# A change to a kernel

A Trainium2 kernel in raw Bass. Each change is traced through the code before it is run; then its result is given, and at the end why.

## The inputs

From the reference program:

~~~python
kernel_name = 'mk_conv_attn_hybrid_d4_conv_nchw128_r4_6cc230'
~~~

The reference program's inputs, by name, type and shape:

~~~text
x: float32 [32, 32, 16, 16]
L0_conv_g: float32 [32]
L0_conv_w_qkv: float32 [384, 32]
L0_conv_mem_kv: float32 [2, 4, 32, 4]
L0_conv_w_out: float32 [32, 128]
L0_conv_b_out: float32 [32]
L1_conv_weight_comp: float32 [32, 169]
L1_conv_kpe: float32 [1, 1, 51, 51]
L2_attn_v_matrix: float32 [4, 8, 1, 32, 32]
L2_attn_q_matrix: float32 [4, 8, 1, 32, 32]
L2_ffn_router_w: float32 [32, 8]
L2_ffn_router_b: float32 [8]
L2_ffn_expert_w: float32 [8, 32, 32]
L2_ffn_expert_b: float32 [8, 32]
L3_attn_Wq: float32 [32, 32]
L3_attn_bq: float32 [32]
L3_attn_Wk: float32 [32, 32]
L3_attn_bk: float32 [32]
L3_attn_Wv: float32 [32, 32]
L3_attn_bv: float32 [32]
L3_attn_Wu: float32 [32, 64]
L3_attn_bu: float32 [64]
L3_attn_pos_w: float32 [1023]
L3_attn_ln_gamma: float32 [64]
L3_attn_ln_beta: float32 [64]
L3_attn_Wf: float32 [64, 32]
L3_attn_bf: float32 [32]
L3_ffn_ffn_w1: float32 [33, 19, 32, 128]
L3_ffn_ffn_b1: float32 [33, 19, 128]
L3_ffn_ffn_w2: float32 [33, 19, 128, 32]
L3_ffn_ffn_b2: float32 [33, 19, 32]
L3_ffn_wq: float32 [33, 19, 32, 32]
L3_ffn_wk: float32 [33, 19, 32, 32]
L3_ffn_wv: float32 [33, 19, 32, 32]
L3_ffn_wo: float32 [33, 19, 32, 32]
L3_ffn_attn_mask: bool [33, 19]
L3_ffn_ffn_mask: bool [33, 19]
~~~

## The kernel

This version passes the check below. Parts that the changes do not touch are left out, as marked.

~~~python
# ... lines 1 to 4 stand in the diff
BF16 = mybir.dt.bfloat16
I32 = mybir.dt.int32
ALU = mybir.AluOpType
ACT = mybir.ActivationFunctionType
AXX = mybir.AxisListType.X
B, C, H, W = 32, 32, 16, 16
N = H * W
J, G = 4, 8
S = N // 128
COLS = G * N
CH = 512
NCH = COLS // CH
HEADS, DH = 4, 32
MEM = 4
KS, CONV_P = 51, 13
R = H - 1
# ... lines 21 to 23 left out
LAYERS, ZHEADS = 4, 8
# ... lines 25 to 30 stand in the diff
def normalise_tokens(nc, m, sem, name, parts, outs, eps, mean_w, gamma=None):
    n = len(parts)
    mean_ready = sem(name + "_mean_ready")
    centred = sem(name + "_centred")
    squared = sem(name + "_squared")
# ... lines 36 to 41 stand in the diff
    def ch(t, k):
        return t[:, k * CH:(k + 1) * CH]
    with nc.Block() as block:
        @block.tensor
        def _(pe):
            for k in range(NCH):
                for i in range(n):
                    mm = pe.matmul(ps[:, k, :], mean_w[:, :], ch(parts[i], k), start=(i == 0), stop=(i == n - 1))
# ... lines 50 to 84 stand in the diff
    inv = sem(name + "_inv")
    done = sem(name + "_done")
    with nc.Block() as block:
# ... lines 88 to 93 stand in the diff
                dve.bn_aggr(m.bag[:, 2 * g:2 * g + 2], m.bst[:, 6 * g:6 * g + 6]).then_inc(moments, 1)
            dve.wait_ge(std, 1)
            dve.reciprocal(m.inv8[:, :], m.std8[:, :]).then_inc(inv, 1)
            dve.wait_ge(inv, 1)
            for g in range(G):
                c = slice(g * N, (g + 1) * N)
                dve.tensor_scalar(dst[:, c], src[:, c], m.bag[:, 2 * g:2 * g + 1], m.inv8[:, g:g + 1],
                                  ALU.subtract, ALU.mult).then_inc(done, 1)
        @block.scalar
# ... lines 103 to 108 stand in the diff
    ek, ekt, vt, qt, qf = m.r0, m.r1, m.r2, m.r3, m.r0
    xn = m.tmpA
    squared = sem("la_squared")
# ... lines 112 to 117 stand in the diff
    knegmax_ready = sem("la_knegmax_ready")
# ... lines 119 to 154 left out
    with nc.Block() as block:
        @block.tensor
# ... lines 157 to 164 stand in the diff
                j, g = unit(u)
                rows = slice(32 * j, 32 * j + 32)
# ... lines 167 to 177 left out
            def transposes(w):
                p, u = divmod(w, UN)
                j, g = unit(u)
                if p == 0:
# ... lines 182 to 184 left out
                    src, ready = ek, kt_ready
# ... lines 186 to 240 left out
        def _(dve):
# ... lines 242 to 260 stand in the diff
                j, g = unit(u)
# ... lines 262 to 269 left out
            dve.tensor_tensor(m.em[:, :].rearrange("p (b m) -> p b m", m=MEM),
                              m.memk[:, None, :].broadcast_to([128, B, MEM]),
                              m.knegmax[:, :, None].broadcast_to([128, B, MEM]), ALU.add).then_inc(memshift_done, 1)
# ... lines 273 to 314 left out
            dve.tensor_tensor(m.w2[:, :, :], ps[:, 4:6, :].rearrange("p a (b c) -> p (a b) c", c=C),
                              m.ksum[:, :, None].broadcast_to([128, B, C]), ALU.mult).then_inc(w2_scaled, 1)
            for k in range(NCH):
                c = slice(k * CH, (k + 1) * CH)
                dve.wait_ge(out_ready, k + 1)
                dve.scalar_tensor_tensor(m.x[:, c], ps[:, k, :], m.bout[:, 0:1], m.x[:, c],
                                         ALU.add, ALU.add).then_inc(added, 1)
        @block.scalar
        def _(act):
# ... lines 324 to 332 stand in the diff
                ready, dst, done = (kt_ready, ekt, kt_copied) if p == 0 else (qt_ready, qf, qt_copied)
# ... lines 334 to 348 left out
            for u in range(UN):
# ... lines 350 to 354 left out
                if u == 6:
                    act.wait_ge(memt_ready, 1)
                    act.activation(m.emt[:, :], ps[:, 4, 0:128], ACT.Copy).then_inc(memt_copied, 1)
# ... lines 358 to 366 left out
        @block.gpsimd
# ... lines 368 to 374 stand in the diff
    yt_ready = sem("cv_zt_ready")
    yt_copied = sem("cv_zt_copied")
    classes = sem("cv_classes")
    stored = sem("cv_stored")
    loaded = sem("cv_loaded")
    t_ready = sem("cv_t_ready")
    t_copied_a = sem("cv_t_copied_a")
# ... lines 382 to 387 stand in the diff
    out_loaded = sem("cv_out_loaded")
    added = sem("cv_added")
    NT = H * S
    with nc.Block() as block:
        @block.sync
        def _(sp):
            sp.wait_ge(classes, CLASSES)
            sp.dma_start(m.scratch_w, m.wclass[:, :, :]).then_inc(stored, 16)
            sp.wait_ge(stored, 16)
            for half, dst in enumerate((m.bl, m.br)):
                for q in range(8):
# ... lines 399 to 404 stand in the diff
                    dst = m.scratch_x.rearrange("b (ci cc) n -> cc b ci n", cc=4)[cc]
                    sp.dma_start(dst[:, 4 * h:4 * h + 4, :], m.co[32 * cc:32 * cc + 32, 4 * h:4 * h + 4, :])\
                        .then_inc(out_stored, 16)
            sp.wait_ge(out_stored, 8 * 16)
# ... lines 409 to 412 left out
        def _(pool):
            wc = m.wcomp[:, :].rearrange("c (a b) -> c a b", a=CONV_P)
            for q, (lo, hi) in enumerate(CLASS_SPANS):
                n = hi - lo + 1
                pool.tensor_copy(m.wclass[:, :, R - hi:R - lo + 1],
                                 wc[:, CLASS0:CLASS0 + CLASSES, CLASS0 + q:CLASS0 + q + 1]
                                 .broadcast_to([C, CLASSES, n])).then_inc(classes, 1)
        @block.tensor
        def _(pe):
            for q in range(NCH):
                for i in range(4):
# ... lines 424 to 432 stand in the diff
                if w < 4:
# ... lines 434 to 436 left out
                onehot, weights = ((m.ol, m.bl), (m.orr, m.br))[s]
                pe.matmul(ps[:, w % 4, :], onehot[:, (R - y) * W:(R - y + 8) * W],
# ... lines 439 to 446 stand in the diff
                    for s in range(S):
# ... lines 448 to 453 left out
        def _(act):
# ... lines 455 to 459 left out
            for w in range(0, NT, 2):
                y, s = divmod(w, S)
                act.wait_ge(t_ready, w + 1)
                act.activation(T[:, s, y, :], ps[:, w % 4, :], ACT.Copy).then_inc(t_copied_a, 1)
            for ci in range(C // 4):
                act.wait_ge(out_ready, ci + 1)
                act.activation(m.co[:, ci, :], ps[:, (4 + ci) % 8, 0:N],
# ... lines 467 to 479 stand in the diff
                dve.tensor_tensor(m.x[:, c], m.x[:, c], m.tmpB[:, c], ALU.add).then_inc(added, 1)
def linear_transformer(nc, m, sem):
    ps = m.ps
# ... lines 483 to 613 left out
    ps = m.ps
# ... lines 615 to 671 left out
            def step(ins):
                nonlocal n
                ins.then_inc(steps, 1)
                n += 1
                dve.wait_ge(steps, n)
# ... lines 677 to 723 left out
        def _(act):
            act.wait_ge(steps, 16)
            act.activation(m.lg[:, :], m.lg[:, :], ACT.Exp).then_inc(exp_done, 1)
            gt_ps = ps[:, 1:3, :].rearrange("p a n -> p (a n)").bitcast(BF16)
            for h in range(2):
                act.wait_ge(gt_ready, h + 1)
                act.activation(m.gt[:, h * 1024:(h + 1) * 1024], gt_ps[:, h * 1024:(h + 1) * 1024],
                               ACT.Copy).then_inc(gt_copied, 1)
        @block.gpsimd
        def _(pool):
            pool.memset(m.gparts[:, :, 3, :], 0.0).then_inc(parts_made, 1)
def squared_attention(nc, m, sem):
    ps = m.ps
# ... lines 737 to 746 left out
    sel_made = sem("sa_sel_made")
# ... lines 748 to 772 left out
    def diagonal(u):
        return m.att[:, u % SLOTS, :, :].rearrange("p k (d n) -> p k d n", n=128)[:, :, 0::2, :]
    with nc.Block() as block:
        @block.sync
        def _(sp):
            sp.dma_start(m.selqk32[:, :], m.d_selqk).then_inc(sel_loaded, 16)
            for x in range(2):
                for p in range(NPART):
                    if p == 0:
                        sp.wait_ge(cast_done, NCH * (x + 1))
                    else:
                        sp.wait_ge(split, NCH * (3 * x + 2) if p == 1 else 3 * NCH * (x + 1))
                    for j in range(J):
                        sp.dma_start(m.qkstack[32 * p:32 * p + 32, x, j, :],
                                     m.qkparts[32 * j:32 * j + 32, x, p, :]).then_inc(stacked, 16)
        @block.tensor
        def _(pe):
# ... lines 790 to 801 left out
            for g in range(G):
                for s in range(S):
                    mm = pe.matmul(ps[:, 4 + g // 2, (g % 2) * N:(g % 2) * N + N],
                                   vtok[:, (2 * g + s) * 128:(2 * g + s + 1) * 128], m.relt[:, s, :],
# ... lines 806 to 812 stand in the diff
                    pe.wait_ge(arranged[x], (w - 4) // 2 + 1)
                pe.matmul(ps[:, w % 4, :], m.selqk[0:32 * NPART, x, hp, :],
                          m.qkstack[0:32 * NPART, x, j, k * CH:(k + 1) * CH],
                          start=True, stop=True).then_inc(arranged_ready, 1)
            def scores(u):
# ... lines 818 to 824 left out
                for s in range(S):
                    for k in range(2):
                        rows = slice(64 * k, 64 * k + 64)
# ... lines 828 to 901 left out
        def _(act):
            for x in range(2):
                for k in range(NCH):
                    c = slice(k * CH, (k + 1) * CH)
                    act.wait_ge(projected, NCH * x + k + 1)
                    act.activation(exact[x][:, c], ps[:, NCH * x + k, :], ACT.Silu,
                                   bias=m.bqk[:, x:x + 1]).then_inc(silu_done, 1)
# ... lines 909 to 917 left out
            def silu(u):
# ... lines 919 to 921 left out
                act.activation(a, a, ACT.Silu, scale=1.0 / AHD).then_inc(act_done, 1)
# ... lines 923 to 928 left out
            silu(NU - 2)
# ... lines 930 to 935 stand in the diff
            pool.wait_ge(v_done, NCH)
# ... lines 937 to 941 left out
            for u in range(1, NU, 2):
                pool.wait_ge(causal_done, u + 1)
                pool.tensor_tensor(diagonal(u), diagonal(u), diagonal(u), ALU.mult).then_inc(diag_squared[1], 1)
    gamma = [(m.gam[:, i:i + 1], m.bet[:, i:i + 1]) for i in range(2)]
    normalise_tokens(nc, m, sem, "sa_norm", [m.sa, m.pa], [m.sa, m.pa], EPS_A, m.blkmean64, gamma)
# ... lines 947 to 953 left out
        def _(pe):
            for i in range(2):
                for k in range(NCH):
                    pe.matmul(ps[:, 4 * i + k, :], m.wubd[:, i, :], z[:, k * CH:(k + 1) * CH],
                              start=True, stop=True).then_inc(u_ready, 1)
            for k in range(NCH):
                pe.wait_ge(gated, NCH + k + 1)
                for i, part in enumerate((m.sa, m.pa)):
                    mm = pe.matmul(ps[:, k, :], m.wfbd[:, i, :], part[:, k * CH:(k + 1) * CH],
                                   start=(i == 0), stop=(i == 1))
                mm.then_inc(f_ready, 1)
# ... lines 965 to 981 left out
        def _(act):
            for k in range(NCH):
                act.wait_ge(f_ready, k + 1)
                act.activation(m.tmpB[:, k * CH:(k + 1) * CH], ps[:, k, :], ACT.Relu,
                               bias=m.bf[:, 0:1]).then_inc(relu_done, 1)
def routed_blocks(nc, m, sem):
    ps = m.ps
# ... lines 989 to 996 left out
    loaded = sem("rb_loaded")
# ... lines 998 to 1232 left out
                def step(ins):
                    nonlocal n
                    ins.then_inc(ctl, 1)
                    n += 1
                    dve.wait_ge(ctl, n)
# ... lines 1238 to 1326 left out
    with nc.Block() as block:
        @block.vector
        def _(dve):
            for k in range(NCH):
                c = slice(k * CH, (k + 1) * CH)
                dve.tensor_tensor(m.x[:, c], m.x[:, c], h[:, c], ALU.add).then_inc(added, 1)
        @block.sync
        def _(sp):
# ... lines 1335 to 1345 stand in the diff
    m.ps = ctx.enter_context(nc.psum_tensor("ps", [128, 8, CH], F32))
    R_ = sb("R", [128, 4 * B * N])
    P_ = sb("P", [128, 2 * COLS])
# ... lines 1349 to 1352 left out
    m.tmpB, m.rstd = Q_[:, 0:COLS], Q_[:, COLS:2 * COLS]
    def view(at, names, dims, dt=F32, base=R_):
        size = 1
        for d in dims:
            size *= d
        t = base[:, at:at + (size // 2 if dt == BF16 else size)]
        if dt != F32:
            t = t.bitcast(dt)
        if len(dims) == 1:
            return t
        letters = "abcde"[:len(dims)]
        kw = {letters[i]: dims[i] for i in range(1, len(dims))}
        return t.rearrange(f"p ({' '.join(letters)}) -> p {' '.join(letters)}", **kw)
    r = B * N
    m.r0, m.r1, m.r2, m.r3 = (view(i * r, "", [B, N]) for i in range(4))
    m.memv_b = view(0, "", [B, 128], base=P_)
    m.ct = view(0, "", [B, 128], base=Q_)
# ... lines 1370 to 1375 stand in the diff
    m.abd = view(at, "", [G, 128]); at += G * 128
    m.pmat = view(at, "", [G, ZHEADS * 32]); at += G * ZHEADS * 32
    m.amat = view(at, "", [G, 32]); at += G * 32
    m.wt = view(at, "", [G, 32]); at += G * 32
    m.rmat = view(at, "", [G, 32]); at += G * 32
    at = 3 * r + COLS + 1024
    m.ewbd = view(at, "", [E, 128])
    m.sele = view(3 * r + 4608 + COLS, "", [E, 128], BF16)
    at = 0
# ... lines 1385 to 1397 left out
    m.selqk = view(COLS, "", [2, 2, 128], BF16, base=P_)
    m.selqk32 = view(COLS + 256, "", [2 * 2 * 128], base=P_)[0:96]
    m.att = view(3 * r, "", [6, 2, 3 * 128])
    m.sa = view(3 * r + 3 * 1536, "", [COLS])
    m.pa = P_[:, 0:COLS]
# ... lines 1403 to 1434 stand in the diff
    m.std8 = sb("std8", [128, G])
    m.inv8 = sb("inv8", [128, G])
    m.kmax = sb("kmax", [128, B])
# ... lines 1438 to 1625 stand in the diff
        def stage(run, *args):
            sems = []
            with ExitStack() as own:
                def sem(name):
                    sems.append(own.enter_context(nc.semaphore(name)))
                    return sems[-1]
                run(nc, m, sem, *args)
                with nc.Block() as block:
                    @block.gpsimd
                    def _(pool):
                        for s in sems:
                            pool.sem_clear(s)
        place(nc, m, ctx)
        m.scratch_w = nc.dram_tensor("scratch_w", [C, CLASSES, 2 * R + 1], F32, kind="Internal").ap()
        m.scratch_x = nc.dram_tensor("scratch_x", [B, C, N], F32, kind="Internal").ap()
# ... lines 1641 to 1652 stand in the diff
        stage(mixture_of_experts)
# ... lines 1654 to 1657 left out
def constants():
# ... lines 1659 to 1672 left out
# ... lines 1673 to 1678 stand in the diff
# ... lines 1679 to 1685 left out
    for name, first, lo in (("ol", 0, -R), ("orr", 1, -R + 8)):
# ... lines 1687 to 1693 left out
def kernel(**inputs):
    import numpy as np
    import concourse.bacc as bacc
# ... lines 1697 to 1736 stand in the diff
    for k, v in arrays.items():
# ... lines 1738 to 1742 left out
~~~

## The check

Each version is built for the chip and then run in the instruction-level simulator with its race detector on. The run must end, and the outputs must be finite and agree with the reference within bounds. A version can fail by a data race, a semaphore race, a deadlock, NaN or inf, wrong values, a read of memory that it has not written, or a refusal by the build. The simulator fills memory that was never written with NaN and refuses most reads of bytes that still belong to an earlier tile. The race detector takes semaphore waits and drains, with what follows from them, as order. Queue order serves between TensorE's matmuls and transposes, except in the row-tile case below; on another engine it does not order a compute instruction's write after an earlier compute instruction's read, whatever the distance. It also counts as data races, when nothing orders them, two engines on one PSUM bank and 32-partition quadrant, reads included; two matmuls from different row tiles of one tiling mode into one bank and quadrant; and two Pool instructions in which different Q7 cores both read or both write the same 16 partitions, the cores being counted from each operand's start partition. A wait on an engine's compute instruction covers its earlier compute instructions. Most reads of SBUF or PSUM bytes last written under another tensor's name are refused, padding included.

## Change 1, to the kernel above

~~~diff
--- before.py
+++ after.py
@@ -1,4 +1,5 @@
 import concourse.bass as bass
+import numpy as np
 from concourse import mybir
 from contextlib import ExitStack
 F32 = mybir.dt.float32
@@ -25,6 +26,8 @@
 E = 8
 AH, AHD = 4, 8
 NB, NOPS, HID = 33, 19, 128
+EARLY = 128 + 2 * 23 * W + 384 + C + MEM + 128 + B + 2 + CONV_P ** 2
+LASTING = 3 * 128 + AH * 32 + 32 + E + J + B + E + 2 * C + 9 + 7 * 128 + J * E + NOPS + NB
 EPS_GN, EPS_T, EPS_A = 1e-5, 1e-5, 1e-3
 class Mem:
     pass
@@ -36,6 +39,7 @@
     var_ready = sem(name + "_var_ready")
     std_ready = sem(name + "_std_ready")
     inverted = sem(name + "_inverted")
+    spread = sem(name + "_spread")
     scaled = sem(name + "_scaled")
     ps = m.ps
     sq = [m.tmpA, m.tmpB]
@@ -50,35 +54,45 @@
                 mm.then_inc(mean_ready, 1)
             for k in range(NCH):
                 pe.wait_ge(squared, n * (k + 1))
-                for i in range(n):
-                    mm = pe.matmul(ps[:, NCH + k, :], mean_w[:, :], ch(sq[i], k), start=(i == 0), stop=(i == n - 1))
-                mm.then_inc(var_ready, 1)
+                for g in (2 * k, 2 * k + 1):
+                    for i in range(n):
+                        mm = pe.matmul(ps[0:B, NCH, 0:N], m.gather[:, g, :], sq[i][:, g * N:(g + 1) * N],
+                                       start=(g == 0 and i == 0), stop=(g == G - 1 and i == n - 1))
+            mm.then_inc(var_ready, 1)
+            pe.wait_ge(inverted, 1)
+            for g in range(G):
+                pe.matmul(ps[:, g // 2, (g % 2) * N:(g % 2) * N + N], m.scatter[:, g, :], m.rstd[0:B, 0:N],
+                          start=True, stop=True).then_inc(spread, 1)
         @block.vector
         def _(dve):
             for k in range(NCH):
                 dve.wait_ge(mean_ready, k + 1)
                 for i in range(n):
                     dve.tensor_tensor(ch(outs[i], k), ch(parts[i], k), ps[:, k, :], ALU.subtract).then_inc(centred, 1)
-            for k in range(NCH):
-                dve.wait_ge(std_ready, k + 1)
-                dve.reciprocal(m.rstd[:, k * CH:(k + 1) * CH], ps[:, k, :]).then_inc(inverted, 1)
-                dve.wait_ge(inverted, k + 1)
+            dve.wait_ge(std_ready, 1)
+            dve.reciprocal(m.rstd[0:B, 0:N], m.rstd[0:B, N:2 * N]).then_inc(inverted, 1)
+            for k in range(NCH):
+                dve.wait_ge(spread, 2 * (k + 1))
                 for i in range(n):
                     o = ch(outs[i], k)
-                    dve.tensor_tensor(o, o, m.rstd[:, k * CH:(k + 1) * CH], ALU.mult).then_inc(scaled, 1)
-                    if gamma:
-                        dve.wait_ge(scaled, 2 * (n * k + i) + 1)
-                        dve.tensor_scalar(o, o, gamma[i][0], gamma[i][1], ALU.mult, ALU.add).then_inc(scaled, 1)
+                    dve.tensor_tensor(o, o, ps[:, k, :], ALU.mult).then_inc(scaled, 1)
         @block.scalar
         def _(act):
             for k in range(NCH):
                 for i in range(n):
                     act.wait_ge(centred, n * k + i + 1)
                     act.activation(ch(sq[i], k), ch(outs[i], k), ACT.Square).then_inc(squared, 1)
-            for k in range(NCH):
-                act.wait_ge(var_ready, k + 1)
-                act.activation(ps[:, k, :], ps[:, NCH + k, :], ACT.Sqrt, bias=eps).then_inc(std_ready, 1)
-def instance_norm(nc, m, sem, name, src, dst):
+            act.wait_ge(var_ready, 1)
+            act.activation(m.rstd[0:B, N:2 * N], ps[0:B, NCH, 0:N], ACT.Sqrt, bias=eps,
+                           scale=1.0 / (C * n)).then_inc(std_ready, 1)
+            if gamma:
+                for k in range(NCH):
+                    for i in range(n):
+                        o = ch(outs[i], k)
+                        act.wait_ge(scaled, n * k + i + 1)
+                        act.activation(o, o, ACT.Identity, bias=gamma[i][1], scale=gamma[i][0])\
+                            .then_inc(centred, 1)
+def instance_norm(nc, m, sem, name, src, dst, src_loaded, beside):
     stats = sem(name + "_stats")
     moments = sem(name + "_moments")
     std = sem(name + "_std")
@@ -88,6 +102,8 @@
         @block.vector
         def _(dve):
             for g in range(G):
+                if src_loaded and g % 2 == 0:
+                    dve.wait_ge(src_loaded[g // 2], 16)
                 dve.bn_stats(m.bst[:, 6 * g:6 * g + 6], src[:, g * N:(g + 1) * N]).then_inc(stats, 1)
             for g in range(G):
                 dve.wait_ge(stats, g + 1)
@@ -103,6 +119,9 @@
         def _(act):
             act.wait_ge(moments, G)
             act.activation(m.std8[:, :], m.bag[:, 1:2 * G:2], ACT.Sqrt, bias=m.eps[:, 0:1]).then_inc(std, 1)
+        @block.sync
+        def _(sp):
+            beside(sp)
 def linear_attention(nc, m, sem):
     ps = m.ps
     UN = G // 2 * J
@@ -112,6 +131,7 @@
     norm2_ready = sem("la_norm2_ready")
     norm_ready = sem("la_norm_ready")
     inv_ready = sem("la_inv_ready")
+    spread = sem("la_spread")
     xn_ready = sem("la_xn_ready")
     proj_ready = sem("la_proj_ready")
     kmax_ready = sem("la_kmax_ready")
@@ -157,8 +177,14 @@
         def _(pe):
             for k in range(NCH):
                 pe.wait_ge(squared, k + 1)
-                pe.matmul(ps[:, 4 + k, :], m.blkone[:, :], m.tmpB[:, k * CH:(k + 1) * CH],
-                          start=True, stop=True).then_inc(norm2_ready, 1)
+                for g in (2 * k, 2 * k + 1):
+                    mm = pe.matmul(ps[0:B, 4, 0:N], m.gather[:, g, :], m.tmpB[:, g * N:(g + 1) * N],
+                                   start=(g == 0), stop=(g == G - 1))
+            mm.then_inc(norm2_ready, 1)
+            pe.wait_ge(inv_ready, 2)
+            for g in range(G):
+                pe.matmul(ps[:, g // 2, (g % 2) * N:(g % 2) * N + N], m.scatter[:, g, :], m.rstd[0:B, 0:N],
+                          start=True, stop=True).then_inc(spread, 1)
             pe.wait_ge(xn_ready, NCH)
             def project(w):
                 p, u = divmod(w, UN)
@@ -242,19 +268,15 @@
             own = sem("la_dve")
             dve.tensor_reduce(m.small[:, 0:1], m.memk[:, :], AXX, ALU.max).then_inc(memmax_ready, 1)
             dve.tensor_scalar(m.gs[:, :], m.gcol[:, :], float(C) ** 0.5, None, ALU.mult).then_inc(own, 1)
+            dve.wait_ge(norm_ready, 1)
+            dve.tensor_scalar(m.rstd[0:B, N:2 * N], m.rstd[0:B, N:2 * N], 1e-12, None, ALU.max).then_inc(inv_ready, 1)
+            dve.wait_ge(inv_ready, 1)
+            dve.reciprocal(m.rstd[0:B, 0:N], m.rstd[0:B, N:2 * N]).then_inc(inv_ready, 1)
+            dve.wait_ge(own, 1)
             for k in range(NCH):
                 c = slice(k * CH, (k + 1) * CH)
-                dve.wait_ge(norm_ready, k + 1)
-                dve.tensor_scalar(m.rstd[:, c], ps[:, k, :], 1e-12, None, ALU.max).then_inc(inv_ready, 1)
-            for k in range(NCH):
-                c = slice(k * CH, (k + 1) * CH)
-                dve.wait_ge(inv_ready, NCH + k if k else NCH)
-                dve.reciprocal(m.rstd[:, c], m.rstd[:, c]).then_inc(inv_ready, 1)
-            dve.wait_ge(own, 1)
-            for k in range(NCH):
-                c = slice(k * CH, (k + 1) * CH)
-                dve.wait_ge(inv_ready, NCH + k + 1)
-                dve.scalar_tensor_tensor(xn[:, c], m.z[:, c], m.gs[:, 0:1], m.rstd[:, c],
+                dve.wait_ge(spread, 2 * (k + 1))
+                dve.scalar_tensor_tensor(xn[:, c], m.z[:, c], m.gs[:, 0:1], ps[:, k, :],
                                          ALU.mult, ALU.mult).then_inc(xn_ready, 1)
             dve.wait_ge(memmax_ready, 1)
             for u in range(UN):
@@ -324,9 +346,8 @@
             for k in range(NCH):
                 c = slice(k * CH, (k + 1) * CH)
                 act.activation(m.tmpB[:, c], m.z[:, c], ACT.Square).then_inc(squared, 1)
-            for k in range(NCH):
-                act.wait_ge(norm2_ready, k + 1)
-                act.activation(ps[:, k, :], ps[:, 4 + k, :], ACT.Sqrt).then_inc(norm_ready, 1)
+            act.wait_ge(norm2_ready, 1)
+            act.activation(m.rstd[0:B, N:2 * N], ps[0:B, 4, 0:N], ACT.Sqrt).then_inc(norm_ready, 1)
             def copy_transposed(p, u):
                 j, g = unit(u)
                 b = j * G + g
@@ -368,7 +389,7 @@
         def _(pool):
             pool.tensor_tensor(m.memv_b[:, :, :], m.memv[:, None, :].broadcast_to([128, B, 128]),
                                m.memmask[:, :, None].broadcast_to([128, B, 128]), ALU.mult).then_inc(memv_masked, 1)
-def peripheral_convolution(nc, m, sem):
+def peripheral_convolution(nc, m, sem, d):
     ps = m.ps
     zt = m.tmpA
     T = m.big
@@ -382,6 +403,8 @@
     t_copied_v = sem("cv_t_copied_v")
     turned = sem("cv_turned")
     turned_copied = sem("cv_turned_copied")
+    made = sem("cv_made")
+    rel_loaded = sem("cv_rel_loaded")
     out_ready = sem("cv_out_ready")
     out_copied = sem("cv_out_copied")
     out_stored = sem("cv_out_stored")
@@ -399,6 +422,11 @@
                     src = bass.AP(tensor=m.scratch_w.tensor, offset=m.scratch_w.offset + (q + half) * (2 * R + 1),
                                   ap=[[1, W], [CLASSES * (2 * R + 1), C], [1, W]])
                     sp.dma_start(dst[16 * q:16 * q + 16, :, :], src).then_inc(loaded, 16)
+            sp.wait_ge(turned_copied, 1)
+            last = d.pos_w.shape[0] - 1
+            for s in range(S):
+                sp.dma_start(m.relt[:, s, :], toeplitz_rows(d.pos_w, last - (N - 1) - 128 * s - 127, 1,
+                                                            (128, [[1, N]]))).then_inc(rel_loaded, 16)
             for h in range(2):
                 sp.wait_ge(out_copied, 4 * (h + 1))
                 for cc in range(4):
@@ -424,9 +452,8 @@
                     t = 4 * q + i
                     mm = pe.transpose(ps[:, q, i * 128:(i + 1) * 128], m.z[:, t * 128:(t + 1) * 128], m.ident[:, :])
                 mm.then_inc(yt_ready, 1)
-            for i, t in enumerate((m.kmat_rev, m.relt)):
-                pe.matmul(ps[:, 4 + i, :], m.exchange[:, :], t[:, :, :].rearrange("p s n -> p (s n)"),
-                          start=True, stop=True).then_inc(turned, 1)
+            pe.matmul(ps[:, 4, :], m.exchange[:, :], m.kmat_rev[:, :, :].rearrange("p s n -> p (s n)"),
+                      start=True, stop=True).then_inc(turned, 1)
             pe.wait_ge(loaded, 16 * 16)
             for w in range(NT):
                 y, s = divmod(w, S)
@@ -439,8 +466,12 @@
                           weights[:, :, :].rearrange("p c x -> p (c x)"), start=True, stop=True).then_inc(t_ready, 1)
             pe.wait_ge(t_copied_a, NT // 2)
             pe.wait_ge(t_copied_v, NT // 2)
-            pe.wait_ge(turned_copied, 2)
+            pe.wait_ge(rel_loaded, 16 * S)
+            pe.matmul(ps[:, 5, :], m.exchange[:, :], m.relt[:, :, :].rearrange("p s n -> p (s n)"),
+                      start=True, stop=True).then_inc(turned, 1)
             for ci in range(C // 4):
+                if ci == 1:
+                    pe.wait_ge(turned_copied, 2)
                 for cc in range(4):
                     c = 4 * ci + cc
                     o = ps[32 * cc:32 * cc + 32, (4 + ci) % 8, 0:N]
@@ -467,13 +498,15 @@
                                ACT.Copy).then_inc(out_copied, 1)
         @block.vector
         def _(dve):
-            for i, t in enumerate((m.kmat, m.relt)):
-                dve.wait_ge(turned, i + 1)
-                dve.tensor_copy(t[:, :, :].rearrange("p s n -> p (s n)"), ps[:, 4 + i, :]).then_inc(turned_copied, 1)
+            dve.wait_ge(turned, 1)
+            dve.tensor_copy(m.kmat[:, :, :].rearrange("p s n -> p (s n)"), ps[:, 4, :]).then_inc(turned_copied, 1)
             for w in range(1, NT, 2):
                 y, s = divmod(w, S)
                 dve.wait_ge(t_ready, w + 1)
                 dve.tensor_copy(T[:, s, y, :], ps[:, w % 4, :]).then_inc(t_copied_v, 1)
+            dve.wait_ge(turned, 2)
+            dve.tensor_copy(m.relt[:, :, :].rearrange("p s n -> p (s n)"), ps[:, 5, :]).then_inc(turned_copied, 1)
+            prepare(dve, m, made)
             dve.wait_ge(out_loaded, 16 * J)
             for k in range(NCH):
                 c = slice(k * CH, (k + 1) * CH)
@@ -806,7 +839,7 @@
                                    start=(s == 0), stop=(s == S - 1))
                 if g % 2:
                     mm.then_inc(pos_ready, 1)
-            pe.wait_ge(sel_made, 1)
+            pe.wait_ge(sel_made, 2)
             pe.wait_ge(stacked, 16 * 2 * NPART * J)
             for w, (k, j, hp, x) in enumerate(arrangement):
                 if w >= 4:
@@ -930,6 +963,7 @@
             silu(NU - 1)
         @block.gpsimd
         def _(pool):
+            pool.memset(m.mparts[:, :, 3, :], 0.0).then_inc(sel_made, 1)
             pool.wait_ge(sel_loaded, 16)
             pool.tensor_copy(m.selqk[0:32 * NPART, :, :, :].rearrange("p x a b -> p (x a b)"),
                              m.selqk32[:, :]).then_inc(sel_made, 1)
@@ -1335,11 +1369,9 @@
             stored = sem("rb_stored")
             for k in range(NCH):
                 sp.wait_ge(added, k + 1)
-                for j in range(J):
-                    sp.dma_start(m.d_out.rearrange("(g j) c n -> j c g n", j=J)[j, :, 2 * k:2 * k + 2, :],
-                                 m.x[32 * j:32 * j + 32, k * CH:(k + 1) * CH].rearrange("c (g n) -> c g n", g=2))\
-                        .then_inc(stored, 16)
-            sp.wait_ge(stored, 16 * J * NCH)
+                sp.dma_start(m.d_out.rearrange("(g j) c n -> (j c) g n", j=J)[:, 2 * k:2 * k + 2, :],
+                             m.x[:, k * CH:(k + 1) * CH].rearrange("p (g n) -> p g n", g=2)).then_inc(stored, 16)
+            sp.wait_ge(stored, 16 * NCH)
 def place(nc, m, ctx):
     def sb(name, shape, dt=F32):
         return ctx.enter_context(nc.sbuf_tensor(name, shape, dt))
@@ -1370,6 +1402,7 @@
     m.big = view(0, "", [S, H, CH])
     m.co = view(3 * r + 4608, "", [C // 4, N])
     at = 2 * r
+    m.qv = view(at, "", [LAYERS * ZHEADS * (128 + 32)])
     m.qbd = view(at, "", [LAYERS, ZHEADS, 128]); at += LAYERS * ZHEADS * 128
     m.vt4 = view(at, "", [LAYERS * ZHEADS * 32]); at += LAYERS * ZHEADS * 32
     m.gbd = view(at, "", [G, 128]); at += G * 128
@@ -1403,32 +1436,33 @@
     m.h = view(0, "", [COLS])
     m.ex = view(COLS, "", [3, 4 * N])
     m.z1 = view(COLS + 12 * N, "", [6, CH])
-    m.ident = sb("ident", [128, 128])
-    m.exchange = sb("exchange", [128, 128])
+    def packed(t, dims_of):
+        out, at = [], 0
+        for dims in dims_of:
+            out.append(view(at, "", dims, base=t))
+            at += int(np.prod(dims))
+        assert at == t.shape[1]
+        return out
+    m.early = sb("early", [128, EARLY])
+    (m.exchange, m.ol, m.orr, m.wqkv, m.wo, m.memk, m.memv, m.memmask, m.gcol, m.bout, wcomp) = packed(
+        m.early, [[128], [23 * W], [23 * W], [384], [C], [MEM], [128], [B], [1], [1], [CONV_P * CONV_P]])
+    m.wcomp = wcomp[0:C]
+    m.lasting = sb("lasting", [128, LASTING])
+    (m.ident, m.blkone, m.causal, m.headmask, m.ident32, m.rank, m.jmask, m.self32, m.rb, m.ebrep, m.bv, m.gam,
+     m.bet, m.bu, m.bf, m.bqk, m.wqkbd, m.wvbd, m.rwbd, m.wubd, m.wfbd, revop, revstep) = packed(
+        m.lasting, [[128], [128], [128], [AH, 32], [32], [E], [J], [B], [E], [C], [C], [2], [2], [2], [1], [2],
+                    [2, 128], [128], [J * E], [2, 128], [2, 128], [NOPS], [NB]])
+    m.revop, m.revstep = revop[0:1], revstep[0:1]
+    m.gather = sb("gather", [128, G, B])
+    m.scatter = sb("scatter", [B, G, 128])
     m.identb = sb("identb", [128, 128], BF16)
-    m.blkone = sb("blkone", [128, 128])
     m.blkmean = sb("blkmean", [128, 128])
     m.blkmean64 = sb("blkmean64", [128, 128])
-    m.causal = sb("causal", [128, 128])
-    m.memmask = sb("memmask", [128, B])
-    m.ident32 = sb("ident32", [128, 32])
-    m.ol = sb("ol", [128, 23 * W])
-    m.orr = sb("orr", [128, 23 * W])
-    m.headmask = sb("headmask", [128, AH, 32])
-    m.rank = sb("rank", [128, E])
-    m.jmask = sb("jmask", [128, J])
     m.selb = sb("selb", [128, B], BF16)
-    m.self32 = sb("self32", [128, B])
-    m.sele32 = view(6 * COLS, "", [E, 128])
+    m.sele32 = view(3 * r + 7168, "", [E, 128])
     m.ones32 = sb("ones32", [128, 32])
     m.eps = sb("eps", [128, 2])
-    m.wqkv = sb("wqkv", [128, 384])
-    m.wo = sb("wo", [128, C])
-    m.memk = sb("memk", [128, MEM])
-    m.memv = sb("memv", [128, 128])
-    m.gcol = sb("gcol", [128, 1])
     m.gs = sb("gs", [128, 1])
-    m.bout = sb("bout", [128, 1])
     m.small = sb("small", [128, 4])
     m.bst = sb("bst", [128, 6 * G])
     m.bag = sb("bag", [128, 2 * G])
@@ -1438,188 +1472,108 @@
     m.knegmax = sb("knegmax", [128, B])
     m.ksum = sb("ksum", [128, B])
     m.memsum = sb("memsum", [128, B])
-    m.em = sb("em", [128, 128])
-    m.emt = sb("emt", [128, 128])
+    m.em = m.blkmean
+    m.emt = m.blkmean64
     m.qmax, m.qsum, m.qinv = (m.z[:, i * 256:(i + 1) * 256] for i in range(3))
     m.w2 = view(0, "", [B, C], base=P_)
-    m.wcomp = sb("wcomp", [C, CONV_P * CONV_P])
     m.wclass = view(COLS, "", [CLASSES, 2 * R + 1], base=P_)[0:C]
     m.bl = view(0, "", [C, W], base=P_)
     m.br = view(CH, "", [C, W], base=P_)
     m.kmat = view(2 * CH, "", [S, N], base=P_)
-    m.kmat_rev = view(COLS + CH, "", [S, N], base=P_)
-    m.rwbd = sb("rwbd", [128, J * E])
-    m.rb = sb("rb", [128, E])
-    m.ebrep = sb("ebrep", [128, C])
     m.ebpart = sb("ebpart", [128, 3, C], BF16)
     m.ebbd = sb("ebbd", [128, 3, 128], BF16)
-    m.wqkbd = sb("wqkbd", [128, 2, 128])
-    m.wvbd = sb("wvbd", [128, 128])
-    m.bqk = sb("bqk", [128, 2])
-    m.bv = sb("bv", [128, C])
-    m.wubd = sb("wubd", [128, 2, 128])
-    m.bu = sb("bu", [128, 2])
-    m.gam = sb("gam", [128, 2])
-    m.bet = sb("bet", [128, 2])
-    m.wfbd = sb("wfbd", [128, 2, 128])
-    m.bf = sb("bf", [128, 1])
     m.relt = sb("relt", [128, S, N])
+    m.kmat_rev = m.relt
     m.wsm = view(COLS + 12 * N + 6 * CH + 2 * N + 1280, "", [4, 128])[0:C]
-    m.w1 = sb("w1", [128, HID])
-    m.w2f = sb("w2f", [128, C])
+    m.w1 = view(0, "", [HID], base=m.early)
+    m.w2f = view(128, "", [C], base=m.early)
     m.b1 = sb("b1", [128, 1])
     m.b2 = sb("b2", [128, 1])
     m.sabd = view(COLS + 12 * N + 6 * CH + 2 * N + 1024, "", [128])
     m.vobd = view(COLS + 12 * N + 6 * CH + 2 * N + 1152, "", [128])
-    m.mx = sb("mx", [128, G, J, S])
-    m.negmx = sb("negmx", [128, S, B])
-    m.mparts = sb("mparts", [128, S, 4, B], BF16)
-    m.mt = sb("mt", [128, S * 128], BF16)
+    m.mx = view(160, "", [G, J, S], base=m.early)
+    m.negmx = view(224, "", [S, B], base=m.early)
+    m.mparts = view(288, "", [S, 4, B], BF16, base=m.early)
+    m.mt = view(416, "", [S * 128], BF16, base=m.early)
     m.rd = view(COLS + 12 * N + 6 * CH, "", [2, N])
     m.hcol = sb("hcol", [C, 1])
     m.state = sb("state", [1, 4], I32)
     m.crow = sb("crow", [1, NOPS])
     m.ckey = sb("ckey", [1, NOPS])
     m.cone = sb("cone", [1, NOPS])
-    m.revop = sb("revop", [1, NOPS])
-    m.revstep = sb("revstep", [1, NB])
     m.code = sb("code", [1, NB])
     m.cand = sb("cand", [1, NB])
     m.codes = view(COLS + 1024, "", [NB, NOPS], base=P_)[0:1]
     m.cprod = view(COLS + 12 * N + 6 * CH + 2 * N, "", [NB, NOPS])[0:1]
-    m.masks = view(5 * COLS, "", [2, NB * NOPS], I32)[0:1]
+    m.masks = view(3 * r + 1792, "", [2, NB * NOPS], I32)[0:1]
+    m.maskf = view(2 * r + 5120, "", [NB * NOPS])[0:1]
     m.csc = sb("csc", [1, 8])
     m.lim = sb("lim", [1, 1])
+def toeplitz_rows(tensor_ap, first, row_step, dims):
+    return bass.AP(tensor=tensor_ap.tensor, offset=tensor_ap.offset + first, ap=[[row_step, dims[0]]] + dims[1])
 def load_first(nc, m, sem, d):
-    zeroed = sem("ld_zeroed")
-    loaded = sem("ld_loaded")
-    made = sem("ld_made")
-    zero = [m.wvbd, m.rwbd]
-    n_zero = len(zero) + 4
-    plain = [(m.ident, d.ident), (m.blkone, d.blkone), (m.causal, d.causal), (m.memmask, d.memmask),
-             (m.ident32, d.ident32), (m.exchange, d.exchange), (m.ol, d.ol), (m.orr, d.orr), (m.rank, d.rank), (m.jmask, d.jmask),
-             (m.self32, d.selb), (m.headmask, d.headmask), (m.revop, d.revop),
-             (m.revstep, d.revstep), (m.wo, d.w_out_t), (m.memk, d.mem_k),
-             (m.wcomp, d.weight_comp)]
-    def whole(t):
-        return t[tuple(slice(None) for _ in t.shape)]
-    rows = []
-    for j in range(J):
-        p = slice(32 * j, 32 * j + 32)
-        rows += [(m.x[p, :].rearrange("c (g n) -> c g n", g=G), d.x.rearrange("(g j) c n -> j c g n", j=J)[j]),
-                 (m.wqkv[p, :], d.w_qkv_t), (m.gcol[p, :], d.g), (m.bout[p, :], d.b_out),
-                 (m.gam[p, :], d.ln_gamma), (m.bet[p, :], d.ln_beta), (m.bqk[p, :], d.bqk), (m.bu[p, :], d.bu), (m.bf[p, :], d.bf)]
-    rows += [(m.memv[:, :], d.mem_v[None, :, :].broadcast_to([B, MEM, 128])),
-             (m.rb[:, :], d.rb.broadcast_to([128, E])), (m.bv[:, :], d.bv.broadcast_to([128, C])),
-             (m.ebrep[:, :], d.eb[None, :, :].broadcast_to([128 // E, E, C]))]
-    blocks = []
-    for j in range(J):
-        p, c = slice(32 * j, 32 * j + 32), slice(32 * j, 32 * j + 32)
-        blocks += [(m.wvbd[p, c], d.wv), (m.rwbd[p, E * j:E * j + E], d.router_w)]
-        for i in range(2):
-            blocks += [(m.wubd[p, i, c], d.wu[:, 32 * i:32 * i + 32]), (m.wfbd[p, i, c], d.wf[32 * i:32 * i + 32, :])]
-        blocks += [(m.wqkbd[p, 0, c], d.wq), (m.wqkbd[p, 1, c], d.wk)]
-    last = d.pos_w.shape[0] - 1
-    for s in range(S):
-        src = bass.AP(tensor=d.pos_w.tensor, offset=d.pos_w.offset + last - (N - 1) - 128 * s - 127,
-                      ap=[[1, 128], [1, N]])
-        rows.append((m.relt[:, s, :], src))
+    x_loaded = [sem(f"ld_x_loaded_{k}") for k in range(NCH)]
+    set_up = sem("ld_set_up")
     with nc.Block() as block:
         @block.sync
         def _(sp):
-            for dst, src in rows:
-                sp.dma_start(dst, src).then_inc(loaded, 16)
-            sp.wait_ge(zeroed, n_zero)
-            for dst, src in blocks[0::2]:
-                sp.dma_start(dst, src).then_inc(loaded, 16)
-            sp.wait_ge(loaded, 16 * (len(rows) + len(plain) + len(blocks)))
+            src = d.x.rearrange("(g j) c n -> (j c) g n", j=J)
+            for k in range(NCH):
+                sp.dma_start(m.x[:, k * CH:(k + 1) * CH].rearrange("p (g n) -> p g n", g=2),
+                             src[:, 2 * k:2 * k + 2, :]).then_inc(x_loaded[k], 16)
+            for s in range(S):
+                for y in range(H // S):
+                    first = KS // 2 - R
+                    src = toeplitz_rows(d.kpe, (first + y + (S - 1 - s) * (H // S)) * KS + first, 1,
+                                        (W, [[KS, H], [1, W]]))
+                    sp.dma_start(m.kmat_rev[16 * y:16 * y + 16, s, :].rearrange("p (y x) -> p y x", y=H),
+                                 src).then_inc(m.loaded_kpe, 16)
         @block.scalar
         def _(act):
-            for dst, src in plain:
-                act.dma_start(whole(dst), src).then_inc(loaded, 16)
-            act.wait_ge(zeroed, n_zero)
-            for dst, src in blocks[1::2]:
-                act.dma_start(dst, src).then_inc(loaded, 16)
+            act.dma_start(m.gather[:, :, :], d.gather).then_inc(m.loaded, 16)
+            act.dma_start(m.scatter[:, :, :], d.scatter).then_inc(m.loaded, 16)
+            act.dma_start(m.early[:, :], d.early).then_inc(m.loaded, 16)
+            act.dma_start(m.lasting[:, :], d.lasting).then_inc(m.loaded, 16)
         @block.gpsimd
         def _(pool):
-            for t in zero:
-                pool.memset(t[:, :], 0.0).then_inc(zeroed, 1)
-            pool.memset(m.wqkbd[:, :, :], 0.0).then_inc(zeroed, 1)
-            pool.memset(m.wubd[:, :, :], 0.0).then_inc(zeroed, 1)
-            pool.memset(m.wfbd[:, :, :], 0.0).then_inc(zeroed, 1)
-            pool.memset(m.mparts[:, :, 3, :], 0.0).then_inc(zeroed, 1)
-        @block.vector
-        def _(dve):
-            n = 0
-            def step(ins):
-                nonlocal n
-                ins.then_inc(made, 1)
-                n += 1
-                dve.wait_ge(made, n)
-            dve.memset(m.eps[:, 0:1], EPS_GN).then_inc(made, 1)
-            dve.memset(m.eps[:, 1:2], EPS_A).then_inc(made, 1)
-            dve.memset(m.ones32[:, :], 1.0).then_inc(made, 1)
-            dve.memset(m.lim[:, :], 64.0).then_inc(made, 1)
-            n = 4
-            dve.wait_ge(loaded, 16 * (len(rows) + len(plain) + len(blocks)))
-            step(dve.tensor_copy(m.identb[:, :], m.ident[:, :]))
-            step(dve.tensor_copy(m.selb[:, :], m.self32[:, :]))
-            step(dve.tensor_scalar(m.blkmean[:, :], m.blkone[:, :], 1.0 / C, None, ALU.mult))
-            step(dve.tensor_scalar(m.blkmean64[:, :], m.blkone[:, :], 0.5 / C, None, ALU.mult))
-            for i in range(3):
-                step(dve.tensor_copy(m.ebpart[:, i, :], m.ebrep[:, :]))
-                step(dve.tensor_tensor(m.ebrep[:, :], m.ebrep[:, :], m.ebpart[:, i, :], ALU.subtract))
-                step(dve.tensor_tensor(m.ebbd[:, i, :].rearrange("p (j c) -> p j c", j=J),
-                                       m.ebpart[:, i, None, :].broadcast_to([128, J, C]),
-                                       m.jmask[:, :, None].broadcast_to([128, J, C]), ALU.mult))
+            pool.memset(m.ones32[:, :], 1.0).then_inc(set_up, 1)
+            pool.memset(m.lim[:, :], 64.0).then_inc(set_up, 1)
+            pool.memset(m.eps[:, 0:1], EPS_GN).then_inc(set_up, 1)
+            pool.memset(m.eps[:, 1:2], EPS_A).then_inc(set_up, 1)
+    instance_norm(nc, m, sem, "gn0", m.x, m.z, x_loaded, lambda sp: sp.wait_ge(m.loaded, 16 * 4))
 def load_second(nc, m, sem, d):
-    zeroed = sem("l2_zeroed")
-    loaded = sem("l2_loaded")
-    made = sem("l2_made")
-    copies = [(m.sele32[:, :, :], d.sele), (m.masks[0:1, 0, :], d.attn_mask), (m.masks[0:1, 1, :], d.ffn_mask)]
-    copies += [(m.vt4[32 * j:32 * j + 32, :].rearrange("d (l i) -> d l i", i=32), d.v_t) for j in range(J)]
-    for j in range(J):
-        p, c = slice(32 * j, 32 * j + 32), slice(32 * j, 32 * j + 32)
-        copies += [(m.qbd[p, :, :, c].rearrange("p l h c -> p (l h) c"), d.q_t), (m.ewbd[p, :, c], d.ew)]
-        copies.append((m.wt[p, :, :], d.ident32[0:32, None, :].broadcast_to([32, G, 32])))
-    for s in range(S):
-        for y in range(H // S):
-            first = KS // 2 - R
-            src = bass.AP(tensor=d.kpe.tensor,
-                          offset=d.kpe.offset + (first + y + (S - 1 - s) * (H // S)) * KS + first,
-                          ap=[[1, W], [KS, H], [1, W]])
-            copies.append((m.kmat_rev[16 * y:16 * y + 16, s, :].rearrange("p (y x) -> p y x", y=H), src))
-    with nc.Block() as block:
-        @block.gpsimd
-        def _(pool):
-            pool.memset(m.qbd[:, :, :, :], 0.0).then_inc(zeroed, 1)
-            pool.memset(m.ewbd[:, :, :], 0.0).then_inc(zeroed, 1)
-        @block.sync
-        def _(sp):
-            sp.wait_ge(zeroed, 2)
-            for dst, src in copies[0::2]:
-                sp.dma_start(dst, src).then_inc(loaded, 16)
-            sp.wait_ge(loaded, 16 * len(copies))
-        @block.scalar
-        def _(act):
-            act.wait_ge(zeroed, 2)
-            for dst, src in copies[1::2]:
-                act.dma_start(dst, src).then_inc(loaded, 16)
-        @block.vector
-        def _(dve):
-            n = 0
-            def step(ins):
-                nonlocal n
-                ins.then_inc(made, 1)
-                n += 1
-                dve.wait_ge(made, n)
-            dve.wait_ge(loaded, 16 * len(copies))
-            step(dve.tensor_copy(m.sele[:, :, :], m.sele32[:, :, :]))
-            cd = m.codes[:, :, :].rearrange("a s o -> a (s o)")
-            step(dve.tensor_copy(cd, m.masks[:, 1, :]))
-            step(dve.tensor_tensor(cd, cd, cd, ALU.add))
-            step(dve.tensor_copy(m.cprod[:, :, :].rearrange("a s o -> a (s o)"), m.masks[:, 0, :]))
-            step(dve.tensor_tensor(cd, cd, m.cprod[:, :, :].rearrange("a s o -> a (s o)"), ALU.add))
+    def start(sp):
+        sp.dma_start(m.qv[:, :], d.qv).then_inc(m.loaded, 16)
+        sp.dma_start(m.ewbd[:, :, :], d.ewbd).then_inc(m.loaded, 16)
+        sp.dma_start(m.sele32[:, :, :], d.sele).then_inc(m.loaded, 16)
+        sp.dma_start(m.masks[:, :, :], d.masks).then_inc(m.loaded, 16)
+        sp.wait_ge(m.loaded_kpe, 16 * S * (H // S))
+    instance_norm(nc, m, sem, "gn1", m.x, m.z, None, start)
+def prepare(dve, m, made):
+    n = 0
+    def step(ins):
+        nonlocal n
+        ins.then_inc(made, 1)
+        n += 1
+        dve.wait_ge(made, n)
+    dve.wait_ge(m.loaded, 16 * 8)
+    step(dve.tensor_copy(m.identb[:, :], m.ident[:, :]))
+    step(dve.tensor_copy(m.selb[:, :], m.self32[:, :]))
+    step(dve.tensor_scalar(m.blkmean[:, :], m.blkone[:, :], 1.0 / C, None, ALU.mult))
+    step(dve.tensor_scalar(m.blkmean64[:, :], m.blkone[:, :], 0.5 / C, None, ALU.mult))
+    for i in range(3):
+        step(dve.tensor_copy(m.ebpart[:, i, :], m.ebrep[:, :]))
+        step(dve.tensor_tensor(m.ebrep[:, :], m.ebrep[:, :], m.ebpart[:, i, :], ALU.subtract))
+        step(dve.tensor_tensor(m.ebbd[:, i, :].rearrange("p (j c) -> p j c", j=J),
+                               m.ebpart[:, i, None, :].broadcast_to([128, J, C]),
+                               m.jmask[:, :, None].broadcast_to([128, J, C]), ALU.mult))
+    step(dve.tensor_copy(m.sele[:, :, :], m.sele32[:, :, :]))
+    step(dve.tensor_copy(m.wt[:, :, :], m.ident32[:, None, :].broadcast_to([128, G, 32])))
+    cd = m.codes[:, :, :].rearrange("a s o -> a (s o)")
+    step(dve.tensor_copy(cd, m.masks[:, 1, :]))
+    step(dve.tensor_tensor(cd, cd, cd, ALU.add))
+    step(dve.tensor_copy(m.maskf[:, :], m.masks[:, 0, :]))
+    step(dve.tensor_tensor(cd, cd, m.maskf[:, :], ALU.add))
 def conv_attn_hybrid(nc, d):
     m = Mem()
     with ExitStack() as ctx:
@@ -1641,12 +1595,12 @@
         m.d_out = d.out
         m.d_selqk = d.selqk
         m.d_small, m.d_w1, m.d_w2, m.d_b1, m.d_b2 = d.small4, d.w1, d.w2, d.b1, d.b2
+        m.loaded = ctx.enter_context(nc.semaphore("loaded"))
+        m.loaded_kpe = ctx.enter_context(nc.semaphore("loaded_kpe"))
         stage(load_first, d)
-        stage(instance_norm, "gn0", m.x, m.z)
         stage(linear_attention)
         stage(load_second, d)
-        stage(instance_norm, "gn1", m.x, m.z)
-        stage(peripheral_convolution)
+        stage(peripheral_convolution, d)
         stage(normalise_tokens, "ln1", [m.x], [m.z], EPS_T, m.blkmean)
         stage(linear_transformer)
         stage(normalise_tokens, "ln2", [m.x], [m.z], EPS_T, m.blkmean)
@@ -1673,6 +1627,10 @@
     out["jmask"] = (live[:, None] & (j[:, None] == np.arange(J))).astype(f)
     out["sele"] = (live[:, None, None] & (e[:, None, None] == np.arange(E)[None, :, None])
                    & (j[:, None, None] == p // C)).astype(f)
+    b = np.arange(B)
+    own = (p[:, None] // C == b[None, :] % J)[:, None, :] & (b[None, None, :] // J == np.arange(G)[None, :, None])
+    out["gather"] = own.astype(f)
+    out["scatter"] = own.transpose(2, 1, 0).astype(f)
     out["selb"] = (live[:, None] & (p[:, None] % 32 == np.arange(B))).astype(f)
     out["headmask"] = np.broadcast_to(np.arange(32)[None, :] // AHD == np.arange(AH)[:, None],
                                       (128, AH, 32)).astype(f)
@@ -1697,40 +1655,53 @@
     from concourse.bass_utils import run_bass_kernel_spmd
     a = {k: np.asarray(v) for k, v in inputs.items()}
     f = "L3_ffn_"
+    def tile(t):
+        return np.tile(t, (J, 1))
+    def diagonal(t):
+        out = np.zeros((J, C, J, t.shape[1]), t.dtype)
+        for j in range(J):
+            out[j, :, j] = t
+        return out.reshape(128, -1)
+    def rows(t, n=128):
+        return np.repeat(t.reshape(1, -1), n, axis=0)
+    def below(t):
+        return np.concatenate([t, np.zeros((128 - t.shape[0], t.shape[1]), t.dtype)])
+    c = constants()
+    eb, ew = a["L2_ffn_expert_b"], a["L2_ffn_expert_w"]
+    wu, wf = a["L3_attn_Wu"], a["L3_attn_Wf"]
+    early = [c["exchange"], c["ol"], c["orr"], tile(a["L0_conv_w_qkv"].T), a["L0_conv_w_out"].T,
+             a["L0_conv_mem_kv"][0].reshape(HEADS * DH, MEM),
+             np.tile(a["L0_conv_mem_kv"][1].transpose(2, 0, 1).reshape(MEM, HEADS * DH), (B, 1)), c["memmask"],
+             tile(a["L0_conv_g"].reshape(C, 1)), tile(a["L0_conv_b_out"].reshape(C, 1)),
+             below(a["L1_conv_weight_comp"])]
+    lasting = [c["ident"], c["blkone"], c["causal"], c["headmask"].reshape(128, -1), c["ident32"], c["rank"],
+               c["jmask"], c["selb"], rows(a["L2_ffn_router_b"]), np.tile(eb, (128 // E, 1)), rows(a["L3_attn_bv"]),
+               tile(a["L3_attn_ln_gamma"].reshape(2, C).T), tile(a["L3_attn_ln_beta"].reshape(2, C).T),
+               tile(a["L3_attn_bu"].reshape(2, C).T), tile(a["L3_attn_bf"].reshape(C, 1)),
+               tile(np.stack([a["L3_attn_bq"], a["L3_attn_bk"]], axis=1)),
+               diagonal(a["L3_attn_Wq"]), diagonal(a["L3_attn_Wk"]), diagonal(a["L3_attn_Wv"]),
+               diagonal(a["L2_ffn_router_w"]), diagonal(wu[:, :C]), diagonal(wu[:, C:]), diagonal(wf[:C]),
+               diagonal(wf[C:]), rows(c["revop"]), rows(c["revstep"])]
+    z_mats = [a["L2_attn_" + n].reshape(LAYERS * ZHEADS, 32, 32).transpose(0, 2, 1)
+              for n in ("q_matrix", "v_matrix")]
     arrays = {
         "x": a["x"].reshape(B, C, N),
-        "g": a["L0_conv_g"].reshape(C, 1),
-        "w_qkv_t": a["L0_conv_w_qkv"].T,
-        "mem_k": a["L0_conv_mem_kv"][0].reshape(HEADS * DH, MEM),
-        "mem_v": a["L0_conv_mem_kv"][1].transpose(2, 0, 1).reshape(MEM, HEADS * DH),
-        "w_out_t": a["L0_conv_w_out"].T,
-        "b_out": a["L0_conv_b_out"].reshape(C, 1),
-        "weight_comp": a["L1_conv_weight_comp"],
+        "early": np.concatenate(early, axis=1),
+        "lasting": np.concatenate(lasting, axis=1),
+        "gather": c["gather"], "scatter": c["scatter"], "sele": c["sele"], "selqk": c["selqk"],
         "kpe": a["L1_conv_kpe"].reshape(KS, KS)[::-1, ::-1],
-        "v_t": a["L2_attn_v_matrix"].reshape(LAYERS * ZHEADS, 32, 32).transpose(2, 0, 1),
-        "q_t": a["L2_attn_q_matrix"].reshape(LAYERS * ZHEADS, 32, 32).transpose(2, 0, 1),
-        "router_w": a["L2_ffn_router_w"],
-        "rb": a["L2_ffn_router_b"].reshape(1, E),
-        "ew": a["L2_ffn_expert_w"].transpose(1, 0, 2),
-        "eb": a["L2_ffn_expert_b"],
-        "wq": a["L3_attn_Wq"], "wk": a["L3_attn_Wk"],
-        "bqk": np.stack([a["L3_attn_bq"], a["L3_attn_bk"]], axis=1),
-        "wv": a["L3_attn_Wv"], "bv": a["L3_attn_bv"].reshape(1, C),
-        "wu": a["L3_attn_Wu"], "bu": a["L3_attn_bu"].reshape(2, C).T,
         "pos_w": a["L3_attn_pos_w"][::-1],
-        "ln_gamma": a["L3_attn_ln_gamma"].reshape(2, C).T,
-        "ln_beta": a["L3_attn_ln_beta"].reshape(2, C).T,
-        "wf": a["L3_attn_Wf"], "bf": a["L3_attn_bf"].reshape(C, 1),
+        "qv": np.concatenate([diagonal(t) for t in z_mats[0]]
+                             + [tile(z_mats[1].transpose(1, 0, 2).reshape(32, -1))], axis=1),
+        "ewbd": np.stack([diagonal(t) for t in ew], axis=1),
+        "masks": np.stack([a[f + "attn_mask"], a[f + "ffn_mask"]]).astype(np.int32).reshape(1, 2, NB * NOPS),
         "small4": np.concatenate([a[f + "wq"].swapaxes(2, 3), a[f + "wk"].swapaxes(2, 3),
                                   a[f + "wv"].swapaxes(2, 3), a[f + "wo"]], axis=3).reshape(NB * NOPS, C, 4 * C),
         "w1": a[f + "ffn_w1"].reshape(NB * NOPS, C, HID),
         "w2": a[f + "ffn_w2"].reshape(NB * NOPS, HID, C),
         "b1": a[f + "ffn_b1"].reshape(NB * NOPS, HID, 1),
         "b2": a[f + "ffn_b2"].reshape(NB * NOPS, C, 1),
-        "attn_mask": a[f + "attn_mask"].astype(np.int32).reshape(1, NB * NOPS),
-        "ffn_mask": a[f + "ffn_mask"].astype(np.int32).reshape(1, NB * NOPS),
     }
-    arrays.update(constants())
     nc = bacc.Bacc("TRN2", target_bir_lowering=False, num_devices=1)
     d = Mem()
     arrays = {k: np.ascontiguousarray(v) for k, v in arrays.items()}
~~~

### Trace

1. The hunks, in order.
   - Header: numpy import, `EARLY`, `LASTING`.
   - `normalise_tokens`: variance goes through `m.gather` into `ps[0:B, NCH, 0:N]`, then back through `m.scatter` into banks 0-3. New semaphore `spread`; gamma moves to ScalarE.
   - `instance_norm`: takes `src_loaded` and `beside`.
   - `linear_attention`: the same gather and scatter, using bank 4 and `m.rstd`.
   - `peripheral_convolution`: `relt` is loaded mid-stage, turned through bank 5, and `prepare` runs on VectorE.
   - `squared_attention`: `sel_made` counts to 2, with an `mparts` memset.
   - Output: four DMAs instead of sixteen.
   - `place`: packed tensors and aliases (`em`, `emt`, `kmat_rev`, `w1`, `mx`, `mparts`, `mt`).
   - Loads: packed DMAs on `m.loaded` and `m.loaded_kpe`.
   - Host: packed arrays.

2. Packed sizes. `early` is 128+368+368+384+32+4+128+32+1+1+169 = 1615, and `EARLY` gives 128+736+384+32+4+128+32+2+169 = 1615. `lasting` is 384+128+32+8+4+32+8+32+32+9+256+128+32+256+256+19+33 = 1649, and `LASTING` gives the same. The host lists follow the same order: `diagonal(wq)`, `diagonal(wk)`, wv, router, wu halves, wf halves. `diagonal` puts block j at rows 32j and columns n·j, as the removed block DMAs did. `np.tile(eb, (16, 1))` gives row p%8, as the old broadcast did.

3. `qv`: the old `q_t[x, lh, y]` was q[lh, y, x]. The new `transpose(0, 2, 1)` matrix has the same entry. V becomes [x, lh, y], as before. The size is 4096+1024 = 5120 floats, exactly `qbd` plus `vt4`.

4. SBUF space: gather and scatter add 2048 bytes per partition. Removed are em and emt (1024), w1 (512), w2f (128), mx (256), negmx (256), mparts (512) and mt (512), 3200 in all. The sum shrinks, so the build still has room.

5. Token variance. Can the accumulation break? `start=(g == 0 and i == 0)` occurs once, `stop` at g=7, i=n-1. The bank is 4, on partitions 0-31, and no other matmul starts there meanwhile. `squared` at n*(k+1) covers slices 2k and 2k+1. `var_ready` is incremented once, after the loop, and ScalarE waits for 1. The scale 1/(32n) is 1/32 or 1/64, matching `blkmean` and `blkmean64`.

6. Spread. The PE waits for `inverted` 1, which VectorE gives only after its last read of mean banks 0-3. Scatter g writes bank g//2, half g%2. The second `start=True` clears bits and leaves the first half's data, as the Trainium skill's PSUM page states. VectorE waits 2, 4, 6, 8 before banks 0, 1, 2, 3, so the writer is already out of the bank being read. K=32 starts at partition 0 every time, so no second row tile appears. `own.transpose(2, 1, 0)` gives [b, g, p], the inverse mapping.

7. Does VectorE overwrite `outs` while ScalarE squares it? `std_ready` is a later ScalarE instruction and covers the squares. With gamma, ScalarE waits for `scaled` n*k+i+1, up to 8 for n=2. Each VectorE write gives one increment. Could ScalarE's increments of `centred` meet a wait wrongly? Its own waits on `centred` all come earlier in its program, up to 8 with eight VectorE increments, and nothing printed waits afterwards. Per-partition scale and bias operands are legal on ScalarE.

8. `linear_attention`. `norm2_ready` is 1, then Sqrt, `norm_ready` 1, the clamp (`inv_ready` 1), the wait, and the reciprocal (`inv_ready` 2). The PE waits for 2. `own` is still waited before `m.gs`. The scaled product reads one PSUM tensor and one SBUF tensor. `ct` aliases all of Q_, but its writers are in omitted lines. Projections wait for `xn_ready` 4, which follows every spread matmul's read of `rstd`.

9. First load. `x_loaded[g // 2]` covers columns 512k, two g each, with a separate semaphore per DMA. `(j c)` merges with stride N, since j steps C*N. `m.loaded`: four DMAs and a wait for 64. Only the full count passes, which is the rule the Trainium skill's DMA page gives for shared semaphores. The Pool memset of `m.eps` lies in the earlier block. No wait uses `set_up`, so the order to the ScalarE read rests on the block's end, the same edge that carries `done` outputs from `instance_norm` to later stages.

10. Second load. Four more DMAs on `m.loaded` bring it to 128, which `prepare` awaits. Are the targets free during gn1 and the convolution? With r = 8192, `qv` takes 2r to 2r+5120, masks 3r+1792 to 3r+3046, ewbd 3r+3072 to 3r+4096, and sele32 3r+7168 to 3r+8192. The convolution uses `big`, 0 to 2r, and `co`, 3r+4608 to 3r+6656. `sele` fills 3r+6656 to 3r+7168. `maskf` takes 2r+5120 to +5747, `wt` ends at 3r+1536. Nothing overlaps. `codes` at COLS+1024 in P_ is clear of `kmat` (1024 to 1536).

11. `kmat_rev` is now `relt`. Sixteen kpe DMAs give 256, and `load_second` waits for 16·2·8 = 256. The PE turns it into bank 4 and VectorE copies it, giving `turned_copied` 1. SP waits for that before overwriting `relt`, so the matmul's read has ended. The PE then waits for `rel_loaded` 32, writes bank 5, and raises `turned` to 2. VectorE copies back into `relt`, giving `turned_copied` 2. At ci=0 bank 4 is used: its earlier reader is covered by `t_copied_v` and `kmat` is complete by the same wait. At ci=1 the PE waits for 2 before bank 5.

12. Deadlock there? VectorE finishes its T copies before `turned` 2. The PE needs those copies and SP's DMA. SP needs `classes`, `stored` and `turned_copied` 1, none of which depends on the PE's later part. SP issues the relt DMAs before waiting for `out_copied`. The chain ends.

13. Moved preparations. `blkmean`, `blkmean64`, `identb`, `selb`, `ebbd` and `wt` are now made during the convolution. The printed linear-attention lines use `em`/`emt` under the `blkmean` names, and ln1 comes after `prepare`. Whether omitted attention lines read `identb` cannot be seen; the printed transposed tiles there are fp32. `wt` equals the old value only if all four 32-row blocks of `ident32` are identities; that definition is omitted.

14. `early` aliases: w1 0-128, w2f 160, mx 224, negmx 288, mparts 416, mt 544, disjoint, over `exchange`, `ol` and a little of `orr`, all finished after the convolution. The `mparts` memset occurs in squared attention, and `sel_made` 2 needs both Pool instructions. The readers are omitted. Nothing printed reads it earlier.

15. Output: four DMAs, wait 64, each after `added` k+1.

16. No fault follows from the printed lines. The riskiest new access is the reuse of `relt`, closed by `sp.wait_ge(turned_copied, 1)`, `pe.wait_ge(rel_loaded, 16 * S)` and `pe.wait_ge(turned_copied, 2)`. What remains is an omitted early reader of a moved constant. The forecast is that it will pass.

Verdict before the run: it passes the check (chance of passing: 80 in 100).

### Result

The version passed the check.

## Why change 1 passed

A near version failed with a semaphore race:

~~~text
SemaphoreRace: DVE (I-102) waits for semaphore $102 ld_x_loaded >= 16, which can be met by SP (I-52) (incremented it to 16) and also by SP (I-55) (incremented it to 64): on hardware the wait may pass after either.
~~~

From that version to this one:

~~~diff
--- before.py
+++ after.py
@@ -104,5 +104,5 @@
             for g in range(G):
                 if src_loaded and g % 2 == 0:
-                    dve.wait_ge(src_loaded, 16 * (g // 2 + 1))
+                    dve.wait_ge(src_loaded[g // 2], 16)
                 dve.bn_stats(m.bst[:, 6 * g:6 * g + 6], src[:, g * N:(g + 1) * N]).then_inc(stats, 1)
             for g in range(G):
@@ -1513,5 +1513,5 @@
     return bass.AP(tensor=tensor_ap.tensor, offset=tensor_ap.offset + first, ap=[[row_step, dims[0]]] + dims[1])
 def load_first(nc, m, sem, d):
-    x_loaded = sem("ld_x_loaded")
+    x_loaded = [sem(f"ld_x_loaded_{k}") for k in range(NCH)]
     set_up = sem("ld_set_up")
     with nc.Block() as block:
@@ -1521,5 +1521,5 @@
             for k in range(NCH):
                 sp.dma_start(m.x[:, k * CH:(k + 1) * CH].rearrange("p (g n) -> p g n", g=2),
-                             src[:, 2 * k:2 * k + 2, :]).then_inc(x_loaded, 16)
+                             src[:, 2 * k:2 * k + 2, :]).then_inc(x_loaded[k], 16)
             for s in range(S):
                 for y in range(H // S):
~~~

The place most likely to break is the start of the first norm. It now begins on quarters of `m.x` while later quarters may still be in flight. Four DMAs are issued from SP without a wait between them. Each lands its own 512 columns, and VectorE starts `bn_stats` on two groups as soon as their quarter is in.

This version gives each DMA its own semaphore, `.then_inc(x_loaded[k], 16)`. The reader waits with `dve.wait_ge(src_loaded[g // 2], 16)`, so only the DMA that wrote those columns can satisfy the wait.

The near version had one `x_loaded` and waited for `16 * (g // 2 + 1)`. The message says that `ld_x_loaded >= 16` can be met by I-52, which took it to 16, and also by I-55, which took it to 64. These are likely the first and fourth x DMAs.

The rule is in the message, and the Trainium skill's DMA page gives the reason. A DMA's 16 increments come from engines that finish independently, so another DMA's early increments can fill the count, and each in-flight slot that is waited for on its own needs its own semaphore. On a chip the near version could therefore read stale columns (not run).

`m.loaded` is also shared, but it is waited on only at the full counts, 64 and 128, so no partial sum can pass.

The trace in hindsight. The forecast was right. Step 9 decided this point: it names "a separate semaphore per DMA" and the full-count wait on `m.loaded`. It closed the matter briefly, and the last step ranked the `relt` reuse as riskiest instead.

Step 4 is false. "gather and scatter add 2048 bytes per partition" should be 5120: gather is 8·32·4 = 1024 and scatter is 8·128·4 = 4096, reserved on every partition. Against the 3200 bytes removed, that is growth of 1920 bytes, so "The sum shrinks" is also false. The build still had room.

Steps 8, 13 and 14 rested partly on left-out lines (writers of `ct`, early readers of `identb`, the definition of `ident32`, readers of `mparts`). The pass settles those doubts for the simulator only.

To carry over. When one bulk load is split into several DMAs so that compute can start on the first part, check that each partial wait has a semaphore fed by that DMA alone; a shared semaphore is sound only when every increment that a wait does not count is ordered after that wait or after the increments that it counts.
